# Graph attention layer with typed edges, segment softmax and layer norm

A Trainium2 kernel in raw Bass, and a series of changes to it. Each change is traced through the code, then its result is given.

The kernel projects node features into per-type key, value and query tables, gathers table rows for batches of four edge steps, and computes a softmax over the edges of each destination node and type before aggregating values. For each batch DVE forms logits and running maxima, PE sums one-hot products into the PSUM windows `win_t` and `win_d`, and DVE's `take_window` adds each window to `node_max` or `node_sum` one batch later. The softmax follows the logits `LAG` batches behind in one loop (short path), or after all logits when a node tile spans too many steps (long path). Engines are ordered by counting semaphores: `upto(b)` is `b + 5`, a starting `CREDIT` of 4 plus one increment per batch.

## The inputs

The reference program's inputs, by name, type and shape:

~~~text
x: float32 [3125, 128]
src: int32 [50000]
dst: int32 [50000]
edge_type_5: int32 [50000]
L0_gnn_W_Q: float32 [5, 8, 128, 16]
L0_gnn_W_K: float32 [5, 8, 128, 16]
L0_gnn_W_V: float32 [5, 8, 128, 16]
L0_gnn_attn_bias: float32 [5, 8]
L0_gnn_out_proj_w: float32 [128, 128]
L0_gnn_out_proj_b: float32 [128]
L0_gnn_ln_gamma: float32 [128]
L0_gnn_ln_beta: float32 [128]
~~~

## The kernel

This version passes the check below. Parts that the changes do not touch are left out, as marked.

~~~python
from contextlib import ExitStack
import concourse.bass as bass
from concourse import mybir
F32 = mybir.dt.float32
BF16 = mybir.dt.bfloat16
I32 = mybir.dt.int32
ALU = mybir.AluOpType
ACT = mybir.ActivationFunctionType
AX_X = mybir.AxisListType.X
P = 128
BIG = 1.0e30
def gnn_layer(nc, x, src, dst, etype, w_q, w_k, w_v, attn_bias, out_w, out_b, gamma, beta, out):
    N, HID = x.shape
    E = src.shape[0]
    R, H, _, D = w_q.shape
    RH = R * H
    TILES = -(-N // P)
    NPAD = TILES * P
    LASTN = N - (TILES - 1) * P
    ROWS = -(-E // P)
    FULL = E // P
    TAIL = E - FULL * P
    B = 4
    STEPS = -(-(ROWS + TILES - 1) // (2 * B)) * 2 * B
    NB = STEPS // B
    NI = NB // 2
    ROWT = -(-STEPS // P)
    RROWS = ROWS + 1
    KW = HID + H
    LAG = 24
    SPAN = B * (LAG - 2) - (B - 1)
    WIN = B * RH
    SCALE = 1.0 / (D ** 0.5)
    DVE_R = list(range(0, R, 2))
    ACT_R = list(range(1, R, 2))
    CPLUS_DONE = 3
    ROWI_DONE = CPLUS_DONE + 5
    ADDR_DONE = ROWI_DONE + 4
    DLOC_DONE = ADDR_DONE + 7
    SHIFT_DONE = DLOC_DONE + 3
    CHK_P = max(p for p in range(1, P + 1) if E % p == 0)
    CHK_C = E // CHK_P
    assert CHK_C + 10 <= ROWT * 3 * P
    assert HID == P and H * D == P and 0 < TAIL < P and B * P == 512
    assert LAG % 2 == 0 and SPAN + 1 < STEPS
    rec = nc.dram_tensor("edge_rows", [RROWS, 3 * P], I32).ap()
    srt = nc.dram_tensor("sorted_edge_rows", [ROWS, 3 * P], I32).ap()
    k_tab = nc.dram_tensor("k_table", [NPAD * R, KW], F32).ap()
    v_tab = nc.dram_tensor("v_table", [NPAD * R, HID], F32).ap()
    q_tab = nc.dram_tensor("q_table", [NPAD * R, HID], F32).ap()
    dflat = nc.dram_tensor("local_dst", [1, ROWT * P * P + 2], F32).ap()
    pen_rows = nc.dram_tensor("run_penalty", [1, ROWT * P * P], F32).ap()
    with ExitStack() as ctx:
        def sb(name, shape, dt=F32):
            return ctx.enter_context(nc.sbuf_tensor(name, shape, dt))
        def sem(name):
            return ctx.enter_context(nc.semaphore(name))
        psum = ctx.enter_context(nc.psum_tensor("psum", [P, 8 * 512], F32))
# ... lines 59 to 93 left out
        acc_row = sb("acc_row", [1, NB + 1], I32)
        spans = sb("spans", [1, STEPS - SPAN - 1])
        long_i = sb("long_i", [1, 2], I32)
        zeros = sb("zeros", [1, WIN], BF16)
# ... lines 98 to 154 left out
        s = {n: sem(n) for n in (
            "s_x s_xs0 s_xs1 s_w s_wo s_vecs s_bias s_pad s_ip s_rec s_lastd s_const s_id s_wot "
            "s_chk chk_done fell_ps flag_rdy in_order sort_mask sort_in sort_dve sort_oh sort_zero sort_cnt sort_add sort_base sort_start "
            "sort_t sort_tc sort_rk sort_spot sort_out sort_placed sort_back "
            "sch sch_ps s_erow s_dfl s_shl s_prow pen0 pen1 addr_ps addr_rdy tr_ps tr_sb edges_rdy zero_rdy "
            "xt_ps xt_sb tab_mm tab_dve tab_act tab_out0 tab_out1 "
            "ist_ready kq0 kq1 logit_done ml_ready oh_ready mlt_ready f_ready fb_ready fe_ready tmax_mm "
            "long_rdy t_acc d_acc win_zero dve_b dve_c dve_d dve_v dve_t "
            "c_oh c_ohtp c_oht c_ex c_sel c_z c_p c_pm c_den "
            "nden_rdy split d_oh d_ohtp d_oht d_ex d_sel "
            "vist_ready v0 v1 v2 v3 wv_ready v_mm agg_rdy "
            "o_tr o_cp o_mm o_ev fin s_out sq_ask sq_got pool_turn act_turn sp_turn pe_turn dve_turn").split()}
        CREDIT = 4
        def upto(b):
            return b + CREDIT + 1
        x_full = x[0:(TILES - 1) * P, :].rearrange("(t p) d -> p t d", p=P)
        out_full = out[0:(TILES - 1) * P, :].rearrange("(t p) d -> p t d", p=P)
        block = ctx.enter_context(nc.Block())
        def pairs(engine, first, end, batch):
            with engine.Fori(first // 2, end // 2) as i:
                for j in range(2):
                    batch(2 * i + j, j)
        def short_of(engine):
            return engine.value_load(long_i[0:1, 1:2], min_val=0, max_val=1)
        def long_of(engine):
            return engine.value_load(long_i[0:1, 0:1], min_val=0, max_val=1)
        @block.sync
        def _(sp):
            sp.dma_start(chk[:, 0:CHK_C], dst.rearrange("(p c) -> p c", p=CHK_P)).then_inc(s["s_chk"], 16)
            sp.dma_start(chk[0:CHK_P - 1, CHK_C:CHK_C + 1], dst[CHK_C:E].rearrange("(p c) -> p c", c=CHK_C)[:, 0:1],
                         allow_slow_non_contiguous=True).then_inc(s["s_chk"], 16)
            sp.dma_start(chk[CHK_P - 1:CHK_P, CHK_C:CHK_C + 1], dst[E - 1:E].rearrange("(p c) -> p c", p=1)).then_inc(s["s_chk"], 16)
            sp.wait_ge(s["s_pad"], 2)
            for n, a in enumerate((src, dst, etype)):
                sp.dma_start(rec[0:FULL, n * P:(n + 1) * P], a[0:FULL * P].rearrange("(c e) -> c e", e=P)).then_inc(s["s_rec"], 16)
                sp.dma_start(rec[FULL:FULL + 1, n * P:n * P + TAIL], a[FULL * P:E].rearrange("(c e) -> c e", c=1)).then_inc(s["s_rec"], 16)
                sp.dma_start(rec[FULL:FULL + 1, n * P + TAIL:(n + 1) * P], pad_row[:, n * P + TAIL:(n + 1) * P]).then_inc(s["s_rec"], 16)
            sp.dma_start(rec[ROWS:RROWS, :], pad_row[:, :]).then_inc(s["s_rec"], 16)
            sp.wait_ge(s["s_rec"], 160)
            sp.wait_ge(s["flag_rdy"], 1)
            with sp.If(sp.value_load(unsorted_i[0:1, 0:1], min_val=0, max_val=1) > 0):
                with sp.Fori(0, ROWS) as n:
                    sp.wait_ge(s["sort_add"], n + 1)
                    sp.sem_inc(s["sp_turn"], 1)
                    sp.dma_start(edge3, rec[bass.ds(n, 1), :].rearrange("c (a e) -> e (c a)", a=3), allow_slow_non_contiguous=True).then_inc(s["sort_in"], 16)
                sp.wait_ge(s["sort_add"], ROWS + 1)
                with sp.Fori(0, ROWS) as n:
                    sp.wait_ge(s["sort_placed"], n + 1)
                    sp.sem_inc(s["sp_turn"], 1)
# ... lines 204 to 218 left out
            def load_tile(t, j):
                sp.dma_start(xs[:, j, :], x[bass.ds(t * P, P), :]).then_inc(s["s_xs0"] if j == 0 else s["s_xs1"], 16)
            def store_tile(t, j):
                done = s["tab_out0"] if j == 0 else s["tab_out1"]
                sp.wait_ge(s["tab_dve"], len(DVE_R) * (t + 1))
                sp.sem_inc(s["sp_turn"], 1)
                sp.wait_ge(s["tab_act"], len(ACT_R) * (t + 1))
                sp.sem_inc(s["sp_turn"], 1)
                sp.dma_start(k_tab[bass.ds(t * (P * R), P * R), :].rearrange("(p r) c -> p r c", r=R), kst[:, j, :, :]).then_inc(done, 16)
                sp.dma_start(v_tab[bass.ds(t * (P * R), P * R), :].rearrange("(p r) c -> p r c", r=R), vst[:, j, :, :]).then_inc(done, 16)
                sp.dma_start(q_tab[bass.ds(t * (P * R), P * R), :].rearrange("(p r) c -> p r c", r=R), qst[:, j, :, :]).then_inc(done, 16)
            load_tile(0, 0)
            load_tile(1, 1)
            with sp.Fori(0, TILES // 2 - 1) as i:
                for j in range(2):
                    sp.wait_ge(s["xt_ps"], 2 * i + j + 1)
# ... lines 235 to 243 left out
            def load_penalty(b, j):
                sp.dma_start(pen_s[:, j, :], pen_rows[:, bass.ds(B * P * b, B * P)].broadcast_to((RH, B * P))).then_inc(s["pen0"] if j == 0 else s["pen1"], 16)
            sp.wait_ge(s["s_prow"], 16)
            load_penalty(0, 0)
            load_penalty(1, 1)
            with sp.Fori(0, NI - 1) as i:
                for j in range(2):
                    sp.wait_ge(s["f_ready"], upto(2 * i + j))
# ... lines 252 to 258 left out
        def _(pool):
# ... lines 260 to 272 left out
            pool.wait_ge(s["flag_rdy"], 1)
            with pool.If(pool.value_load(unsorted_i[0:1, 0:1], min_val=0, max_val=1) > 0):
                pool.sem_inc(s["sort_placed"], 1)
                nc.gpsimd.affine_select(out=below, in_=ones[:], compare_op=ALU.is_gt, fill=0.0, base=0,
                                        pattern=[[-1, P]], channel_multiplier=1).then_inc(s["sort_mask"], 1)
                nc.gpsimd.affine_select(out=above, in_=ones[:], compare_op=ALU.is_gt, fill=0.0, base=0,
                                        pattern=[[1, P]], channel_multiplier=-1).then_inc(s["sort_mask"], 1)
                with pool.Fori(0, ROWS) as n:
                    pool.wait_ge(s["sort_spot"], n + 1)
                    pool.sem_inc(s["pool_turn"], 1)
# ... lines 283 to 293 left out
            pool.wait_ge(s["tab_out1"], 48 * (TILES // 2))
            with pool.Fori(0, NI) as i:
                for j in range(2):
                    b = 2 * i + j
# ... lines 298 to 300 left out
                    for k in range(B):
                        nc.gpsimd.indirect_dma_start(kg[:, j, k, :], None, k_tab, bass.IndirectOffsetOnAxis(ap=ist[:, j, 0, k:k + 1], axis=0)).then_inc(done, 16)
                        nc.gpsimd.indirect_dma_start(qg[:, j, k, :], None, q_tab, bass.IndirectOffsetOnAxis(ap=ist[:, j, 1, k:k + 1], axis=0)).then_inc(done, 16)
            with pool.Fori(0, NB // 4) as i:
                for q in range(4):
                    pool.wait_ge(s["vist_ready"], upto(4 * i + q))
# ... lines 307 to 311 left out
        def _(act):
# ... lines 313 to 323 left out
            def table_tile(t, j, free):
                act.wait_ge(s["xt_ps"], t + 1)
                nc.scalar.copy(xt[:, j, :], bank[5 + j][:, 0:P]).then_inc(s["xt_sb"], 1)
                if free is not None:
                    act.wait_ge(*free)
                for r in ACT_R:
                    act.wait_ge(s["tab_mm"], R * t + r + 1)
                    nc.scalar.copy(kst[:, j, r, 0:HID], bank[r][:, 0:HID])
                    nc.scalar.copy(vst[:, j, r, :], bank[r][:, HID:2 * HID])
                    nc.scalar.mul(qst[:, j, r, :], bank[r][:, 2 * HID:3 * HID], SCALE).then_inc(s["tab_act"], 1)
            for t in range(2):
                table_tile(t, t, None)
            with act.Fori(1, TILES // 2) as i:
                for j in range(2):
                    table_tile(2 * i + j, j, (s["tab_out0"] if j == 0 else s["tab_out1"], 48 * i))
            table_tile(TILES - 1, 0, (s["tab_out0"], 48 * (TILES // 2)))
            act.wait_ge(s["edges_rdy"], 1)
            def stage_indices(b, j):
                nc.scalar.copy(ist[:, j, 0, :], kidx[:, bass.ds(B * b, B)])
                nc.scalar.copy(ist[:, j, 1, :], qidx[:, bass.ds(B * b, B)]).then_inc(s["ist_ready"], 1)
            stage_indices(0, 0)
            stage_indices(1, 1)
            def logits_batch(b, j):
                act.wait_ge(s["logit_done"], upto(b))
                act.sem_inc(s["act_turn"], 1)
                stage_indices(b + 2, j)
            def last_edges(b, j):
                act.wait_ge(s["tmax_mm"], upto(b - 2))
                act.wait_ge(s["fb_ready"], upto(b))
                act.sem_inc(s["act_turn"], 1)
                for k in range(B):
                    last = nc.scalar.activation(fe[:, j, k, :], back_ps[:, (j * B + k) * RH:(j * B + k + 1) * RH], ACT.Copy,
                                                scale=islast[:, bass.ds(B * b + k, 1)])
                last.then_inc(s["fe_ready"], 1)
            def one_hot_back(b, j):
                act.wait_ge(s["c_ex"], upto(b - 2))
                act.wait_ge(s["c_ohtp"], upto(b))
                nc.scalar.copy(oht[:, j, :, :].rearrange("p b n -> p (b n)"), turn_ps[j]).then_inc(s["c_oht"], 1)
            def exponential(b, j):
                act.wait_ge(s["c_z"], upto(b))
                act.sem_inc(s["act_turn"], 1)
                nc.scalar.activation(prob[:, bass.ds(B * b, B), :], zed[:, j, :, :], ACT.Exp).then_inc(s["c_p"], 1)
            def both_batches(b, j):
                logits_batch(b, j)
                exponential(b - LAG, j)
                last_edges(b, j)
                one_hot_back(b - LAG + 1, 1 - j)
            def logits_only(b, j):
                logits_batch(b, j)
                last_edges(b, j)
            def softmax_only(b, j):
                one_hot_back(b + 1, 1 - j)
                exponential(b, j)
            pairs(act, 0, LAG, logits_only)
            act.wait_ge(s["long_rdy"], 1)
            with act.If(short_of(act) > 0):
                one_hot_back(0, 0)
                pairs(act, LAG, NB, both_batches)
            with act.If(long_of(act) > 0):
                pairs(act, LAG, NB, logits_only)
                one_hot_back(0, 0)
                pairs(act, 0, NB - LAG, softmax_only)
            pairs(act, NB - LAG, NB - 2, softmax_only)
            softmax_only(NB - 2, 0)
            exponential(NB - 1, 1)
            def stage_value_indices(b, q):
                nc.scalar.copy(ist[:, q // 2, q % 2, :], kidx[:, bass.ds(B * b, B)]).then_inc(s["vist_ready"], 1)
            for q in range(2):
                stage_value_indices(q, q)
            with act.Fori(0, NB // 4) as i:
                for q in range(4):
                    b = 4 * i + q
# ... lines 396 to 410 left out
        def _(pe):
# ... lines 412 to 414 left out
            def addrs_of(which, b):
                return nc.values_load_multi_w_load_instructions(
                    addr_row[0:1, which, bass.ds(B * b, B)], engines=[mybir.EngineType.PE], min_val=0,
                    max_val=(TILES - 1) * (P if which else RH), skip_runtime_bounds_check_because="tiles are clamped to TILES - 1 when the schedule is made")[1]
            def window_addrs_of(b):
                return nc.values_load_multi_w_load_instructions(
                    rel_row[0:1, bass.ds(B * b, B)], engines=[mybir.EngineType.PE], min_val=0, max_val=WIN - RH,
                    skip_runtime_bounds_check_because="a step is at most one node tile on from the step before")[1]
# ... lines 423 to 428 left out
            pe.wait_ge(s["flag_rdy"], 1)
            with pe.If(pe.value_load(unsorted_i[0:1, 0:1], min_val=0, max_val=1) > 0):
                with pe.Fori(0, ROWS) as n:
                    pe.wait_ge(s["sort_oh"], n + 1)
                    pe.sem_inc(s["pe_turn"], 1)
# ... lines 434 to 437 left out
                mm(bank[2][:, 0:TILES], above, count, start=False, stop=True).then_inc(s["sort_start"], 1)
                with pe.Fori(0, ROWS) as n:
                    pe.wait_ge(s["sort_oh"], n + ROWS + 1)
                    pe.sem_inc(s["pe_turn"], 1)
# ... lines 442 to 466 left out
            def table_tile(t, j, loads, first):
# ... lines 468 to 472 left out
                for r in range(R):
                    if not first:
                        if r in DVE_R:
                            pe.wait_ge(s["tab_dve"], len(DVE_R) * t - len(DVE_R) + DVE_R.index(r) + 1)
                        else:
                            pe.wait_ge(s["tab_act"], len(ACT_R) * t - len(ACT_R) + ACT_R.index(r) + 1)
                    mm(bank[r][:, 0:3 * HID], xt[:, j, :], w_all[:, r, :, :].rearrange("k a c -> k (a c)"),
                       start=True, stop=True).then_inc(s["tab_mm"], 1)
            for t in range(2):
                table_tile(t, t, 16, t == 0)
            with pe.Fori(1, TILES // 2) as i:
                for j in range(2):
                    table_tile(2 * i + j, j, 16 * i + 16, False)
            table_tile(TILES - 1, 0, 16 * (TILES // 2 + 1), False)
            pe.wait_ge(s["zero_rdy"], 1)
            def masked_logits(b, j):
                pe.wait_ge(s["f_ready"], upto(b - 2))
                pe.wait_ge(s["ml_ready"], upto(b))
                pe.sem_inc(s["pe_turn"], 1)
                for k in range(B):
                    last = nc.tensor.transpose(ml_ps[j][0:RH, k * P:(k + 1) * P], ml[:, j, k, :, :].rearrange("p r h -> p (r h)"), ident[:])
                last.then_inc(s["mlt_ready"], 1)
            def maxima_back(b, j):
                pe.wait_ge(s["fe_ready"], upto(b - 2))
                pe.wait_ge(s["f_ready"], upto(b))
                pe.sem_inc(s["pe_turn"], 1)
                for k in range(B):
                    last = nc.tensor.transpose(back_ps[:, (j * B + k) * RH:(j * B + k + 1) * RH], fwd[:, j, k * P:(k + 1) * P], ident[0:RH, 0:RH])
                last.then_inc(s["fb_ready"], 1)
            def to_nodes(window, at, one_hot, values, done):
                mm(window, zeros[0:1, 0:P], zeros[0:1, :], start=True, stop=True)
                for k in range(B):
                    last = mm(window[:, bass.ds(at[k], RH)], one_hot[:, k, :], values[:, k, :],
                              start=False, stop=True, skip_group_check=True)
                last.then_inc(done, 1)
            def maxima_to_nodes(b, j):
                at = window_addrs_of(b)
                pe.wait_ge(s["oh_ready"], upto(b))
                pe.wait_ge(s["t_acc"], upto(b))
                pe.wait_ge(s["fe_ready"], upto(b))
                pe.sem_inc(s["pe_turn"], 1)
                to_nodes(win_t, at, oh[:, j, :, :], fe[:, j, :, :], s["tmax_mm"])
            def sums_to_nodes(b, j):
                at = window_addrs_of(b)
                pe.wait_ge(s["d_acc"], upto(b))
                pe.wait_ge(s["c_pm"], upto(b))
                pe.sem_inc(s["pe_turn"], 1)
                to_nodes(win_d, at, oh[:, 2 + j, :, :], pm[:, j, :, :, :].rearrange("p b r h -> p b (r h)"), s["c_den"])
            def turn_c(b, j):
                pe.wait_ge(s["c_oht"], upto(b - 2))
                pe.wait_ge(s["c_oh"], upto(b))
                for k in range(B):
                    last = nc.tensor.transpose(turn_ps[j][:, k * P:(k + 1) * P], oh[:, 2 + j, k, :], ident[:])
                last.then_inc(s["c_ohtp"], 1)
            def expand_c(b, j, maxima):
                at = addrs_of(0, b)
                pe.wait_ge(s["c_sel"], upto(b - 1))
                pe.wait_ge(s["c_oht"], upto(b))
                pe.wait_ge(s["t_acc"], upto(maxima + 1))
                pe.sem_inc(s["pe_turn"], 1)
                for k in range(B):
                    last = mm(exp_ps[:, k * RH:(k + 1) * RH], oht[:, j, k, :], node_max[:, bass.ds(at[k], RH)], start=True, stop=True)
                last.then_inc(s["c_ex"], 1)
            def both_batches(b, j):
                masked_logits(b, j)
                maxima_back(b, j)
                sums_to_nodes(b - LAG, j)
                maxima_to_nodes(b, j)
                turn_c(b - LAG + 1, 1 - j)
                expand_c(b - LAG + 1, 1 - j, b - 1)
            def logits_only(b, j):
                masked_logits(b, j)
                maxima_back(b, j)
                maxima_to_nodes(b, j)
            def softmax_only(b, j):
                turn_c(b + 1, 1 - j)
                expand_c(b + 1, 1 - j, NB - 1)
                sums_to_nodes(b, j)
            pairs(pe, 0, LAG, logits_only)
            pe.wait_ge(s["long_rdy"], 1)
            with pe.If(short_of(pe) > 0):
                turn_c(0, 0)
                expand_c(0, 0, LAG - 2)
                pairs(pe, LAG, NB, both_batches)
            with pe.If(long_of(pe) > 0):
                pairs(pe, LAG, NB, logits_only)
                turn_c(0, 0)
                expand_c(0, 0, NB - 1)
                pairs(pe, 0, NB - LAG, softmax_only)
            pairs(pe, NB - LAG, NB - 2, softmax_only)
            softmax_only(NB - 2, 0)
            sums_to_nodes(NB - 1, 1)
# ... lines 565 to 578 left out
            def aggregate(b, q):
                at = addrs_of(1, b)
                pe.wait_ge(s["wv_ready"], upto(b))
                pe.sem_inc(s["pe_turn"], 1)
                for k in range(B):
                    last = mm(agg_ps[:, bass.ds(at[k], HID)], oh[:, q, k, :], prod[:, q % 2, k, :],
                              start=False, stop=True, skip_group_check=True)
                last.then_inc(s["v_mm"], 1)
            turn_and_expand_d(0, 0)
            with pe.Fori(0, NB // 4 - 1) as i:
                for q in range(4):
                    turn_and_expand_d(4 * i + q + 1, (q + 1) % 4)
# ... lines 591 to 595 left out
            def project(t):
                pe.wait_ge(s["o_cp"], t + 1)
                if t >= 2:
                    pe.wait_ge(s["o_ev"], t - 1)
                mm(bank[2 + t % 2][:, 0:HID], agt[:, t % 2, :], wo_t[:], start=True, stop=True).then_inc(s["o_mm"], 1)
# ... lines 601 to 609 left out
        def _(dve):
            V = nc.vector
            for name in ("logit_done", "ml_ready", "oh_ready", "f_ready", "t_acc", "d_acc", "c_oh", "c_sel", "c_z", "c_pm", "d_oh", "d_sel", "wv_ready"):
                dve.sem_inc(s[name], CREDIT)
            class Chain:
                def __init__(self, name, base=0):
                    self.sem, self.n, self.base = s[name], 0, base
                def link(self, ins):
                    self.n += 1
                    ins.then_inc(self.sem, 1)
                    dve.wait_ge(self.sem, self.base + self.n)
# ... lines 621 to 628 left out
            with dve.If(dve.value_load(unsorted_i[0:1, 0:1], min_val=0, max_val=1) > 0):
                SPLIT = 7
                def split_edge(c, row):
                    dve.wait_ge(s["sort_in"], 16 * row + 16)
                    c.link(V.tensor_copy(dst_f, edge3[:, 1:2]))
                    c.link(V.tensor_scalar(hi_i, edge3[:, 1:2], 7, None, ALU.logical_shift_right))
                    c.link(V.tensor_copy(hi_f, hi_i))
                    c.link(V.tensor_scalar(lo_f, hi_f, -float(P), None, ALU.mult))
                    c.link(V.tensor_tensor(lo_f, lo_f, dst_f, ALU.add))
                    c.link(V.tensor_scalar(oh_lo, iota_n[:], lo_f, None, ALU.is_equal))
                    c.link(V.tensor_scalar(oh_hi, iota_n[:, 0:TILES], hi_f, None, ALU.is_equal))
# ... lines 640 to 642 left out
                dve.sem_inc(s["sort_add"], 1)
                with dve.Fori(0, ROWS) as n:
                    c = Chain("sort_dve", SPLIT * n)
                    split_edge(c, n)
# ... lines 647 to 660 left out
                PLACE = SPLIT + 13
                with dve.Fori(0, ROWS) as n:
                    c = Chain("sort_dve", PLACE * n + SPLIT * ROWS)
                    split_edge(c, n + ROWS)
# ... lines 665 to 712 left out
            V.tensor_copy(acc_row[:, 1:NB + 1], by_batch[:, :, 0]).then_inc(s["addr_rdy"], 1)
            V.tensor_tensor(spans[:], addr_row[:, 0, 0:STEPS - SPAN - 1], addr_row[:, 0, SPAN + 1:STEPS], ALU.is_equal).then_inc(s["addr_rdy"], 1)
            dve.wait_ge(s["addr_rdy"], 6)
            V.tensor_reduce(fell[0:1, :], spans[:], AX_X, ALU.max).then_inc(s["addr_rdy"], 1)
# ... lines 717 to 743 left out
            V.memset(fwd[:, 1, B * P - 1:B * P], -BIG).then_inc(s["dve_turn"], 1)
            V.memset(x_n[:, TILES - 1, :], 0.0).then_inc(s["dve_turn"], 1)
            dve.wait_ge(s["s_bias"], 32 * R)
            def table_tile(t, j, free):
                if free is not None:
                    dve.wait_ge(*free)
                for r in DVE_R:
                    dve.wait_ge(s["tab_mm"], R * t + r + 1)
                    V.tensor_copy(kst[:, j, r, 0:HID], bank[r][:, 0:HID])
                    V.tensor_copy(vst[:, j, r, :], bank[r][:, HID:2 * HID])
                    V.tensor_scalar(qst[:, j, r, :], bank[r][:, 2 * HID:3 * HID], SCALE, None, ALU.mult).then_inc(s["tab_dve"], 1)
            for t in range(2):
                table_tile(t, t, None)
            with dve.Fori(1, TILES // 2) as i:
                for j in range(2):
                    table_tile(2 * i + j, j, (s["tab_out0"] if j == 0 else s["tab_out1"], 48 * i))
            table_tile(TILES - 1, 0, (s["tab_out0"], 48 * (TILES // 2)))
            V.memset(node_max[:], 0.0).then_inc(s["win_zero"], 1)
            V.memset(node_sum[:], 0.0).then_inc(s["win_zero"], 1)
            V.memset(win_d, 0.0).then_inc(s["win_zero"], 1)
            dve.wait_ge(s["tab_act"], len(ACT_R) * TILES)
            V.memset(win_t, 0.0).then_inc(s["zero_rdy"], 1)
            dve.wait_ge(s["win_zero"], 3)
            dve.wait_ge(s["zero_rdy"], 1)
            def one_hots(b, slot, done):
                for k in range(B):
                    last = V.tensor_scalar(oh[:, slot, k, :], iota_n[:], dloc[:, bass.ds(B * b + k, 1)], None, ALU.is_equal)
                last.then_inc(done, 1)
            def per_type(t, b):
                return t[:, bass.ds(B * b, B), :].unsqueeze(3).broadcast_to((P, B, R, H))
            PER_B = 3
            def logits_batch(b, j):
                c = Chain("dve_b", PER_B * b)
                dve.wait_ge(s["kq0"] if j == 0 else s["kq1"], 16 * B * (b - j) + 32 * B)
                c.link(V.tensor_tensor(prod[:, j, :, :], kg[:, j, :, 0:HID], qg[:, j, :, :], ALU.mult))
                c.link(V.tensor_reduce(lsum[:, j, :, :], prod[:, j, :, :].rearrange("p b (h d) -> p b h d", h=H), AX_X, ALU.add))
                V.tensor_tensor(logit[:, bass.ds(B * b, B), :], lsum[:, j, :, :], kg[:, j, :, HID:KW], ALU.add).then_inc(s["logit_done"], 1)
                dve.wait_ge(s["tmax_mm"], upto(b - 2))
                dve.wait_ge(s["logit_done"], upto(b))
                c.link(V.tensor_tensor(ml[:, j, :, :, :], logit[:, bass.ds(B * b, B), :].unsqueeze(2).broadcast_to((P, B, R, H)),
                                       per_type(tmask, b), ALU.mult))
                V.tensor_tensor(ml[:, j, :, :, :], ml[:, j, :, :, :], per_type(tpen, b), ALU.add).then_inc(s["ml_ready"], 1)
                one_hots(b, j, s["oh_ready"])
                assert c.n == PER_B
            def scan(b, j):
                dve.wait_ge(s["f_ready"], upto(b - 1))
                dve.wait_ge(s["fb_ready"], upto(b - 2))
                dve.wait_ge(s["pen0"] if j == 0 else s["pen1"], 8 * (b - j) + 16)
                dve.wait_ge(s["mlt_ready"], upto(b))
                V.tensor_tensor_scan(fwd[:, j, :], pen_s[:, j, :], ml_ps[j][0:RH, :], fwd[:, 1 - j, B * P - 1:B * P],
                                     ALU.add, ALU.max).then_inc(s["f_ready"], 1)
            def take_window(b, nodes, window, summed, taken):
                at = dve.value_load(acc_row[0:1, bass.ds(b, 1)], min_val=0, max_val=(TILES - 1) * RH)
                dve.wait_ge(taken, upto(b - 1))
                dve.sem_inc(s["dve_turn"], 1)
                dve.wait_ge(summed, upto(b - 1))
                dve.sem_inc(s["dve_turn"], 1)
                V.tensor_tensor(nodes[:, bass.ds(at, WIN)], nodes[:, bass.ds(at, WIN)], window, ALU.add).then_inc(taken, 1)
            def pick_type(c, b, sel, src_bank, parts, tsel, expanded, taken):
                dve.wait_ge(expanded, upto(b))
                c.link(V.tensor_tensor(sel, src_bank[:, 0:parts * B * RH].rearrange("p (g n) -> p g n", n=parts * H),
                                       tmask[:].rearrange("p s r -> p (s r)")[:, bass.ds(B * R * b, B * R)].unsqueeze(2).broadcast_to((P, B * R, parts * H)),
                                       ALU.mult))
                dve.sem_inc(taken, 1)
                c.link(V.tensor_reduce(tsel, sel.rearrange("p (b r) (n h) -> p b h (r n)", b=B, h=H), AX_X, ALU.add))
            PER_C = 3
            def shifted_logits(b, j):
                c = Chain("dve_c", PER_C * b)
                pick_type(c, b, sel[:, j, :, :], exp_ps, 1, tsel[:, j, :, :], s["c_ex"], s["c_sel"])
                c.link(V.tensor_tensor(zed[:, j, :, :], logit[:, bass.ds(B * b, B), :], tsel[:, j, :, :], ALU.subtract))
                V.tensor_scalar(zed[:, j, :, :], zed[:, j, :, :], 0.0, None, ALU.min).then_inc(s["c_z"], 1)
                assert c.n == PER_C
            def exponentials_by_type(b, j):
                dve.wait_ge(s["c_den"], upto(b - 2))
                dve.wait_ge(s["c_p"], upto(b))
                V.tensor_tensor(pm[:, j, :, :, :], prob[:, bass.ds(B * b, B), :].unsqueeze(2).broadcast_to((P, B, R, H)),
                                per_type(tmask, b), ALU.mult).then_inc(s["c_pm"], 1)
            def take_max(b):
                take_window(b, node_max, win_t, s["tmax_mm"], s["t_acc"])
            def take_sum(b):
                take_window(b, node_sum, win_d, s["c_den"], s["d_acc"])
            def both_batches(b, j):
                logits_batch(b, j)
                take_max(b)
                shifted_logits(b - LAG, j)
                scan(b, j)
                exponentials_by_type(b - LAG, j)
                take_sum(b - LAG)
                one_hots(b - LAG + 1, 3 - j, s["c_oh"])
            def logits_only(b, j):
                logits_batch(b, j)
                take_max(b)
                scan(b, j)
            def softmax_only(b, j):
                shifted_logits(b, j)
                take_sum(b)
                one_hots(b + 1, 3 - j, s["c_oh"])
                exponentials_by_type(b, j)
            pairs(dve, 0, LAG, logits_only)
            dve.wait_ge(s["long_rdy"], 1)
            with dve.If(short_of(dve) > 0):
                one_hots(0, 2, s["c_oh"])
                pairs(dve, LAG, NB, both_batches)
                take_max(NB)
            with dve.If(long_of(dve) > 0):
                pairs(dve, LAG, NB, logits_only)
                take_max(NB)
                one_hots(0, 2, s["c_oh"])
                pairs(dve, 0, NB - LAG, softmax_only)
            pairs(dve, NB - LAG, NB - 2, softmax_only)
            softmax_only(NB - 2, 0)
            shifted_logits(NB - 1, 1)
            take_sum(NB - 1)
            exponentials_by_type(NB - 1, 1)
            take_sum(NB)
            c = Chain("split")
            sums = node_sum[:, 0:TILES * RH].rearrange("p (g h) -> p g h", h=H)
            dve.wait_ge(s["d_acc"], upto(NB))
            for n in range(2):
                c.link(V.tensor_copy(node3[:, :, n, :], sums))
                c.link(V.tensor_tensor(sums, sums, node3[:, :, n, :], ALU.subtract))
            c.link(V.tensor_copy(node3[:, :, 2, :], sums))
            V.memset(psum[:, 0:7 * 512], 0.0).then_inc(s["nden_rdy"], 1)
            PER_D = 5
            def value_batch(b, j, slot, ahead, landed):
                c = Chain("dve_d", PER_D * b)
                pick_type(c, b, sel3[:, j, :, :], bank[7], 3, tsel[:, j, :, :], s["d_ex"], s["d_sel"])
                c.link(V.tensor_scalar(tsel[:, j, :, :], tsel[:, j, :, :], 1e-12, None, ALU.add))
                c.link(V.reciprocal(tsel[:, j, :, :], tsel[:, j, :, :]))
                c.link(V.tensor_tensor(att[:, j, :, :], prob[:, bass.ds(B * b, B), :], tsel[:, j, :, :], ALU.mult))
                dve.wait_ge(s["v_mm"], upto(b - 2))
                dve.wait_ge(s[f"v{slot}"], landed)
                V.tensor_tensor(prod[:, j, :, :].rearrange("p b (h d) -> p (b h) d", h=H), vg[:, slot, :, :].rearrange("p b (h d) -> p (b h) d", h=H),
                                att[:, j, :, :].rearrange("p b h -> p (b h)").unsqueeze(2).broadcast_to((P, B * H, D)), ALU.mult).then_inc(s["wv_ready"], 1)
                if ahead:
                    one_hots(b + 2, (slot + 2) % 4, s["d_oh"])
                assert c.n == PER_D
            one_hots(0, 0, s["d_oh"])
            one_hots(1, 1, s["d_oh"])
            with dve.Fori(0, NB // 4 - 1) as i:
                for j4 in range(4):
                    value_batch(4 * i + j4, j4 % 2, j4, True, 16 * B * i + 16 * B)
# ... lines 886 to 896 left out
            def bc(v):
                return v.unsqueeze(2).broadcast_to((P, TILES, HID))
            def all_tiles(v):
                return v.unsqueeze(1).broadcast_to((P, TILES, HID))
            def centre_and_scale(n):
                c.link(V.tensor_reduce(mu[:], hh[:], AX_X, ALU.add))
                c.link(V.tensor_scalar(mu[:], mu[:], 1.0 / HID, None, ALU.mult))
                c.link(V.tensor_tensor(hh[:], hh[:], bc(mu[:]), ALU.subtract))
                c.link(V.tensor_tensor(sq[:], hh[:], hh[:], ALU.mult))
                c.link(V.tensor_reduce(var[:], sq[:], AX_X, ALU.add))
                c.link(V.tensor_scalar(var[:], var[:], 1.0 / HID, 1e-5, ALU.mult, ALU.add))
                dve.sem_inc(s["sq_ask"], 1)
                dve.wait_ge(s["sq_got"], n + 1)
                c.link(V.reciprocal(var[:], var[:]))
# ... lines 911 to 918 left out
INPUTS = ["x", "src", "dst", "edge_type_5", "L0_gnn_W_Q", "L0_gnn_W_K", "L0_gnn_W_V", "L0_gnn_attn_bias",
          "L0_gnn_out_proj_w", "L0_gnn_out_proj_b", "L0_gnn_ln_gamma", "L0_gnn_ln_beta"]
def kernel(**inputs):
    import numpy as np
    import concourse.bacc as bacc
    from concourse.bass_utils import run_bass_kernel_spmd
    nc = bacc.Bacc("TRN2", target_bir_lowering=False, num_devices=1)
    arrays, args = {}, []
    for name in INPUTS:
        a = np.ascontiguousarray(inputs[name])
        arrays[f"in_{name}_dram"] = a
        args.append(nc.dram_tensor(f"in_{name}_dram", a.shape, mybir.dt.from_np(a.dtype), kind="ExternalInput").ap())
    out = nc.dram_tensor("out_0_dram", inputs["x"].shape, F32, kind="ExternalOutput").ap()
    gnn_layer(nc, *args, out)
    r = run_bass_kernel_spmd(nc, [arrays], core_ids=[0])
    return r.results[0]["out_0_dram"]
~~~

## The check

Each version is built for the chip and then run in the instruction-level simulator with its race detector on. The run must end, and the outputs must be finite and agree with the reference within bounds. A version can fail by a data race (a PSUM bank conflict among them), a semaphore race, a deadlock, NaN or inf, wrong values, a read of memory that it has not written, or a refusal by the build. The simulator fills memory that was never written with NaN and refuses most reads of bytes that still belong to an earlier tile.

## Change 1, to the kernel above

~~~diff
--- before.py
+++ after.py
@@ -528,7 +528,7 @@
                 at = addrs_of(0, b)
                 pe.wait_ge(s["c_sel"], upto(b - 1))
                 pe.wait_ge(s["c_oht"], upto(b))
-                pe.wait_ge(s["t_acc"], upto(maxima + 1))
+                pe.wait_ge(s["t_acc"], upto(maxima))
                 pe.sem_inc(s["pe_turn"], 1)
                 for k in range(B):
                     last = mm(exp_ps[:, k * RH:(k + 1) * RH], oht[:, j, k, :], node_max[:, bass.ds(at[k], RH)], start=True, stop=True)
~~~

The change lowers by one batch the `t_acc` count for which `expand_c` waits before PE reads `node_max`. Two things are to be checked: whether PE's earlier `t_acc` wait in `maxima_to_nodes` puts batch `maxima` into `node_max` before each `expand_c` of the short path, and whether `take_max(NB)` has finished before every `expand_c` that passes `NB - 1`.

`take_max(b)` adds the window that `maxima_to_nodes(b - 1)` filled and brings `t_acc` to `upto(b)`, so batch `maxima` needs `upto(maxima + 1)`. In PE's short `both_batches(b, j)`, `maxima_to_nodes(b, j)` stands ahead of `expand_c(b - LAG + 1, 1 - j, b - 1)` and holds PE at `pe.wait_ge(s["t_acc"], upto(b))`. That is the old count, so batch `b - 1` is in. Before `expand_c(0, 0, LAG - 2)`, `maxima_to_nodes(23)` has waited for `upto(23)`, which puts batch 22 in.

With `NB - 1` the wait now covers only `take_max(NB - 1)`. On the long path DVE issues `take_max(NB)` and then `one_hots(0, 2, s["c_oh"])`, and `turn_c(0, 0)` waits for that `c_oh`. Its increment sits on the fourth instruction behind the add in DVE's strict FIFO. After the short path the first such call is `expand_c` for batch `NB - 23`. It waits for `c_sel` at `upto(NB - 24)`, which `shifted_logits(NB - 24)` posts in the tail loop, behind `take_max(NB)`. Every read therefore follows the add.

Verdict: it passes the check.

Result: the version passed the check.

## Change 2, on top of change 1

~~~diff
--- before.py
+++ after.py
@@ -508,13 +508,13 @@
             def maxima_to_nodes(b, j):
                 at = window_addrs_of(b)
                 pe.wait_ge(s["oh_ready"], upto(b))
-                pe.wait_ge(s["t_acc"], upto(b))
+                pe.wait_ge(s["t_acc"], upto(b - 1))
                 pe.wait_ge(s["fe_ready"], upto(b))
                 pe.sem_inc(s["pe_turn"], 1)
                 to_nodes(win_t, at, oh[:, j, :, :], fe[:, j, :, :], s["tmax_mm"])
             def sums_to_nodes(b, j):
                 at = window_addrs_of(b)
-                pe.wait_ge(s["d_acc"], upto(b))
+                pe.wait_ge(s["d_acc"], upto(b - 1))
                 pe.wait_ge(s["c_pm"], upto(b))
                 pe.sem_inc(s["pe_turn"], 1)
                 to_nodes(win_d, at, oh[:, 2 + j, :, :], pm[:, j, :, :, :].rearrange("p b r h -> p b (r h)"), s["c_den"])
@@ -794,7 +794,7 @@
                                      ALU.add, ALU.max).then_inc(s["f_ready"], 1)
             def take_window(b, nodes, window, summed, taken):
                 at = dve.value_load(acc_row[0:1, bass.ds(b, 1)], min_val=0, max_val=(TILES - 1) * RH)
-                dve.wait_ge(taken, upto(b - 1))
+                dve.wait_ge(taken, upto(b - 2))
                 dve.sem_inc(s["dve_turn"], 1)
                 dve.wait_ge(summed, upto(b - 1))
                 dve.sem_inc(s["dve_turn"], 1)
@@ -858,7 +858,7 @@
             take_sum(NB)
             c = Chain("split")
             sums = node_sum[:, 0:TILES * RH].rearrange("p (g h) -> p g h", h=H)
-            dve.wait_ge(s["d_acc"], upto(NB))
+            dve.wait_ge(s["d_acc"], upto(NB - 1))
             for n in range(2):
                 c.link(V.tensor_copy(node3[:, :, n, :], sums))
                 c.link(V.tensor_tensor(sums, sums, node3[:, :, n, :], ALU.subtract))
~~~

The change lowers by one batch the `t_acc` and `d_acc` counts awaited in `maxima_to_nodes`, `sums_to_nodes`, `take_window` and ahead of the `split` chain. Two things are to be checked: whether `take_sum(b)` has read `win_d` before `sums_to_nodes(b)` clears it in every path, and whether `take_sum(NB)`'s write of `node_sum` has landed before the first `split` copy reads it.

`take_sum(b)` reads `win_d`, which holds batch `b - 1`, and brings `d_acc` to `upto(b)`. `sums_to_nodes(b)` opens by clearing that window with `mm(window, zeros[0:1, 0:P], zeros[0:1, :], start=True, stop=True)`. It now waits for `d_acc` at `upto(b - 1)` and `c_pm` at `upto(b)`. In DVE's `softmax_only`, `take_sum(b)` precedes `exponentials_by_type(b, j)`, so `c_pm` covers the read. In the short `both_batches` the two stand the other way round. At `b` = 24, `sums_to_nodes(0)` needs `d_acc` at 4, the bare `CREDIT`, and `c_pm` at 5, posted by the DVE instruction ahead of the add of `take_sum(0)`. PE's clear and DVE's read of `win_d` then meet in one PSUM bank with nothing ordering them.

Ahead of the `split` chain, `upto(NB - 1)` is reached by `take_sum(NB - 1)`. The first copy reads `sums` directly behind the add of `take_sum(NB)`, and the Trainium skill's VectorE page says the DRAIN does not make a same-engine read-after-write safe. This second fault lies after the last batch, so the `win_d` conflict is met first.

Verdict: it fails with a data race.

Result: the version failed with a data race.

~~~text
PsumBankConflict: PSUM bank conflict (core 0): PE WRITE(psum) and the earlier DVE READ(psum) both use PSUM bank 7, partitions 0-31, and nothing orders them: the earlier instruction is DVE instruction #566 and engine PE is only synchronized with DVE instructions through #565. Two engines may not access one 2048-byte PSUM bank within the same 32-partition quadrant at the same time, reads included and whether or not their bytes overlap (here partitions 0-127 on DVE and 0-127 on PE): the bank is one single-ported RAM per partition and the hardware does not arbitrate. On trn2 the NEFF runs to completion and NRT reports TRAINIUM_NC_ERROR_TYPE_PSUM_COLLISION (NRT_EXEC_COMPLETED_WITH_ERR, code 1004), a colliding read can return corrupted data and a colliding Activation or DVE write is mostly dropped; measured for every pairing of a PE write, an Activation read or write and a DVE read or write in one block, clean across quadrants and across banks. Order the two with a semaphore wait, or put them on different banks. (neuron-cc's scheduler fences such pairs, in a pass concourse does not run; Tile serializes the accesses to each PSUM bank.)
[cut]
~~~

## Change 3, to the kernel above

~~~diff
--- before.py
+++ after.py
@@ -508,7 +508,7 @@
             def maxima_to_nodes(b, j):
                 at = window_addrs_of(b)
                 pe.wait_ge(s["oh_ready"], upto(b))
-                pe.wait_ge(s["t_acc"], upto(b))
+                pe.wait_ge(s["t_acc"], upto(b - 1))
                 pe.wait_ge(s["fe_ready"], upto(b))
                 pe.sem_inc(s["pe_turn"], 1)
                 to_nodes(win_t, at, oh[:, j, :, :], fe[:, j, :, :], s["tmax_mm"])
~~~

The change lowers by one batch the `t_acc` count for which `maxima_to_nodes` waits before PE clears and refills `win_t`. Two things are to be checked: whether `fe_ready` at `upto(b)` implies, in every path, that `take_max(b)` has finished reading `win_t`, and whether `expand_c` still reads `node_max` only after the batches it needs are added.

`take_max(b)` reads `win_t`, and `maxima_to_nodes(b)` clears it. The chain behind `fe_ready` at `upto(b)` runs backwards as follows: `last_edges(b, j)` on ACT waits for `fb_ready` at `upto(b)`; `maxima_back(b, j)` on PE raises it after `pe.wait_ge(s["f_ready"], upto(b))`; `scan(b, j)` on DVE raises `f_ready` when its `tensor_tensor_scan` completes. In DVE's `logits_only` the order is `logits_batch`, `take_max`, `scan`; in `both_batches` it is `logits_batch`, `take_max`, `shifted_logits`, `scan`. Both long-path and short-path loops use one of these two. DVE's queue is a strict FIFO by the Trainium skill's PSUM page, so the add's read of `win_t` ends before the scan completes and before PE's clear.

`expand_c` keeps its own `pe.wait_ge(s["t_acc"], upto(maxima + 1))`. On the short path that is `upto(b)`, so `take_max(b)` has added batch `b - 1`. For `expand_c(0, 0, LAG - 2)` it is `upto(23)`, and for `NB - 1` it is `upto(NB)`, the increment of `take_max(NB)`. No read of `node_max` leaned on the lowered wait.

Verdict: it passes the check.

Result: the version passed the check.
